# FFN up-projection: the high part of the normalised activations moves to fp16, with 16-bit weights, plus fp32r copies of it for the low-rank path

A Trainium2 kernel in raw Bass, reviewed for correctness before it was run.

## The reference

~~~python
import numpy as np
import jax
import jax.numpy as jnp
def _softmax(x, axis=-1):
    return jax.nn.softmax(x, axis=axis)
def _gelu(x):
    return jax.nn.gelu(x, approximate=True)
def _silu(x):
    return jax.nn.silu(x)
def _sigmoid(x):
    return jax.nn.sigmoid(x)
def _layernorm(x, axis=-1, eps=1e-05):
    m = jnp.mean(x, axis=axis, keepdims=True)
    v = jnp.var(x, axis=axis, keepdims=True)
    return (x - m) / jnp.sqrt(v + eps)
def _scatter_add(tgt, idx, src, axis=0):
    return tgt.at[idx].add(src)
def _segment_sum(src, seg, n):
    return jax.ops.segment_sum(src, seg, n)
kernel_name = 'mk_xattn_ffn_d1_seqx_r2_a4c3f5'
def setup_inputs(seed: int=0):
    np.random.seed(seed)
    _w = jnp.asarray
    def _rec_inputs():
        import jax
        import jax.numpy as jnp
        _rk = jax.random.key(seed)
        x = -0.0003929 + 0.9999 * jax.random.normal(jax.random.fold_in(_rk, 1), (16, 256, 512), jnp.float32)
        _lenS = 256 - jax.random.randint(jax.random.fold_in(_rk, 7), (16,), 0, max(1, 256 // 4) + 1, jnp.int32)
        _lenS2 = 256 - jax.random.randint(jax.random.fold_in(_rk, 8), (16,), 0, max(1, 256 // 4) + 1, jnp.int32)
        _ctx_768P = jax.random.normal(jax.random.fold_in(_rk, 11), (16, 16, 384), jnp.float32)
        _ctx_768c = jax.random.dirichlet(jax.random.fold_in(_rk, 511), 0.3 * jnp.ones((16,), jnp.float32), (16, 256))
        _ctx_768t = jnp.einsum('bsk,bkd->bsd', _ctx_768c, _ctx_768P)
        _ctx_768t = _ctx_768t * jax.lax.rsqrt(jnp.mean(jnp.square(_ctx_768t)) + 1e-12) * 0.953939
        ctx_768 = -7.36909e-05 + 0.999899 * (_ctx_768t + 0.3 * jax.random.normal(jax.random.fold_in(_rk, 611), (16, 256, 384), jnp.float32))
        return (x, ctx_768)
    x, ctx_768 = _rec_inputs()
    def _L0_xattn_setup():
        import jax, jax.numpy as jnp
        import numpy as np
        EPS = 1e-05
        def layernorm(x, g, b):
            mu = jnp.mean(x, axis=-1, keepdims=True)
            var = jnp.mean(jnp.square(x - mu), axis=-1, keepdims=True)
            return (x - mu) * jax.lax.rsqrt(var + EPS) * g + b
        key = jax.random.key(seed)
        ks = jax.random.split(key, 12)
        B, L1, L2 = (8, 1024, 1024)
        D1, D2, E = (512, 384, 512)
        s1, s2, se = (D1 ** (-0.5), D2 ** (-0.5), E ** (-0.5))
        return {'modality1': jax.random.normal(ks[0], (B, L1, D1), jnp.float32), 'modality2': jax.random.normal(ks[1], (B, L2, D2), jnp.float32), 'ln1_g': jnp.ones((D1,), jnp.float32), 'ln1_b': jnp.zeros((D1,), jnp.float32), 'ln2_g': jnp.ones((D2,), jnp.float32), 'ln2_b': jnp.zeros((D2,), jnp.float32), 'Wq': jax.random.normal(ks[2], (D1, E), jnp.float32) * s1, 'bq': jax.random.normal(ks[3], (E,), jnp.float32) * 0.01, 'Wk': jax.random.normal(ks[4], (D2, E), jnp.float32) * s2, 'bk': jax.random.normal(ks[5], (E,), jnp.float32) * 0.01, 'Wv': jax.random.normal(ks[6], (D2, E), jnp.float32) * s2, 'bv': jax.random.normal(ks[7], (E,), jnp.float32) * 0.01, 'Wo': jax.random.normal(ks[8], (E, D1), jnp.float32) * se, 'bo': jax.random.normal(ks[9], (D1,), jnp.float32) * 0.01}
    _L0_xattn_all = _L0_xattn_setup()
    _L0_xattn_in = {k: v for k, v in _L0_xattn_all.items() if k in ('ln1_g', 'ln1_b', 'ln2_g', 'ln2_b', 'Wq', 'bq', 'Wk', 'bk', 'Wv', 'bv', 'Wo', 'bo')}
    del _L0_xattn_all
    def _L0_ffn_setup():
        import jax, jax.numpy as jnp
        import numpy as np
        def _bitlinear(x, w_latent):
            scale = jax.lax.stop_gradient(jnp.clip(jnp.mean(jnp.abs(w_latent), axis=1, keepdims=True), 1e-05, None))
            tern = jnp.clip(jnp.round(w_latent / scale), -1.0, 1.0)
            w = w_latent + jax.lax.stop_gradient(tern - w_latent)
            return x @ (w * scale).T
        key = jax.random.key(seed)
        ks = jax.random.split(key, 6)
        dim, hidden, rank = (512, 2048, 16)
        B, S = (4, 2048)
        x = jax.random.normal(ks[0], (B, S, dim), dtype=jnp.float32)
        w_fc = 0.02 * jax.random.normal(ks[1], (hidden, dim), dtype=jnp.float32)
        w_proj = 0.02 * jax.random.normal(ks[2], (dim, hidden), dtype=jnp.float32)
        u = 0.02 * jax.random.normal(ks[3], (hidden, rank), dtype=jnp.float32)
        v = 0.02 * jax.random.normal(ks[4], (rank, dim), dtype=jnp.float32)
        fast_b = jax.random.normal(ks[5], (rank, rank), dtype=jnp.float32)
        gate = jnp.float32(0.05)
        return {'x': x, 'fast_b': fast_b, 'w_fc': w_fc, 'w_proj': w_proj, 'u': u, 'v': v, 'gate': gate}
    _L0_ffn_all = _L0_ffn_setup()
    _L0_ffn_in = {k: v for k, v in _L0_ffn_all.items() if k in ('fast_b', 'w_fc', 'w_proj', 'u', 'v', 'gate')}
    del _L0_ffn_all
    return {'x': x, 'ctx_768': ctx_768, 'L0_xattn_ln1_g': _L0_xattn_in['ln1_g'], 'L0_xattn_ln1_b': _L0_xattn_in['ln1_b'], 'L0_xattn_ln2_g': _L0_xattn_in['ln2_g'], 'L0_xattn_ln2_b': _L0_xattn_in['ln2_b'], 'L0_xattn_Wq': _L0_xattn_in['Wq'], 'L0_xattn_bq': _L0_xattn_in['bq'], 'L0_xattn_Wk': _L0_xattn_in['Wk'], 'L0_xattn_bk': _L0_xattn_in['bk'], 'L0_xattn_Wv': _L0_xattn_in['Wv'], 'L0_xattn_bv': _L0_xattn_in['bv'], 'L0_xattn_Wo': _L0_xattn_in['Wo'], 'L0_xattn_bo': _L0_xattn_in['bo'], 'L0_ffn_fast_b': _L0_ffn_in['fast_b'], 'L0_ffn_w_fc': _L0_ffn_in['w_fc'], 'L0_ffn_w_proj': _L0_ffn_in['w_proj'], 'L0_ffn_u': _L0_ffn_in['u'], 'L0_ffn_v': _L0_ffn_in['v'], 'L0_ffn_gate': _L0_ffn_in['gate']}
def reference(x, ctx_768, L0_xattn_ln1_g, L0_xattn_ln1_b, L0_xattn_ln2_g, L0_xattn_ln2_b, L0_xattn_Wq, L0_xattn_bq, L0_xattn_Wk, L0_xattn_bk, L0_xattn_Wv, L0_xattn_bv, L0_xattn_Wo, L0_xattn_bo, L0_ffn_fast_b, L0_ffn_w_fc, L0_ffn_w_proj, L0_ffn_u, L0_ffn_v, L0_ffn_gate):
    import jax
    import jax.numpy as jnp
    def _L0_xattn_ref(modality1, modality2, ln1_g, ln1_b, ln2_g, ln2_b, Wq, bq, Wk, bk, Wv, bv, Wo, bo):
        import jax, jax.numpy as jnp
        import numpy as np
        EPS = 1e-05
        def layernorm(x, g, b):
            mu = jnp.mean(x, axis=-1, keepdims=True)
            var = jnp.mean(jnp.square(x - mu), axis=-1, keepdims=True)
            return (x - mu) * jax.lax.rsqrt(var + EPS) * g + b
        E = Wq.shape[1]
        scaling = E ** (-0.5)
        x1 = layernorm(modality1, ln1_g, ln1_b)
        x2 = layernorm(modality2, ln2_g, ln2_b)
        q = x1 @ Wq + bq
        k = x2 @ Wk + bk
        v = x2 @ Wv + bv
        scores = jnp.einsum('bqe,bke->bqk', q, k) * scaling
        attn = jax.nn.softmax(scores, axis=-1)
        ctx = jnp.einsum('bqk,bke->bqe', attn, v)
        return ctx @ Wo + bo
    def _L0_ffn_ref(x, fast_b, w_fc, w_proj, u, v, gate):
        import jax, jax.numpy as jnp
        import numpy as np
        def _bitlinear(x, w_latent):
            scale = jax.lax.stop_gradient(jnp.clip(jnp.mean(jnp.abs(w_latent), axis=1, keepdims=True), 1e-05, None))
            tern = jnp.clip(jnp.round(w_latent / scale), -1.0, 1.0)
            w = w_latent + jax.lax.stop_gradient(tern - w_latent)
            return x @ (w * scale).T
        h = _bitlinear(x, w_fc) + gate * (x @ v.T @ fast_b.T @ u.T)
        r = jnp.maximum(h, 0.0)
        return _bitlinear(r * r, w_proj)
    x = x + _L0_xattn_ref(_layernorm(x, axis=-1), ctx_768, L0_xattn_ln1_g, L0_xattn_ln1_b, L0_xattn_ln2_g, L0_xattn_ln2_b, L0_xattn_Wq, L0_xattn_bq, L0_xattn_Wk, L0_xattn_bk, L0_xattn_Wv, L0_xattn_bv, L0_xattn_Wo, L0_xattn_bo)
    x = x + _L0_ffn_ref(_layernorm(x, axis=-1), L0_ffn_fast_b, L0_ffn_w_fc, L0_ffn_w_proj, L0_ffn_u, L0_ffn_v, L0_ffn_gate)
    return x
_drawn_inputs = setup_inputs
def setup_inputs(seed=0):
    import zlib
    import numpy as np
    out = dict(_drawn_inputs(seed))
    spreads = {'L0_xattn_ln1_g': (1.0, 0.2),
     'L0_xattn_ln1_b': (0.0, 0.524),
     'L0_xattn_ln2_g': (1.0, 0.2),
     'L0_xattn_ln2_b': (0.0, 0.1)}
    factors = {'L0_xattn_bq': 29.161,
     'L0_xattn_bk': 64.0,
     'L0_xattn_bv': 7.08,
     'L0_xattn_bo': 6.797,
     'L0_ffn_fast_b': 8.0,
     'L0_ffn_u': 8.0,
     'L0_ffn_v': 8.0}
    for name, (base, spread) in spreads.items():
        noise = np.random.default_rng([zlib.crc32(name.encode()), seed]).standard_normal(out[name].shape)
        drawn = base * np.exp(spread * noise) if base else spread * noise
        out[name] = jnp.asarray(drawn.astype(out[name].dtype))
    for name, factor in factors.items():
        out[name] = (out[name] * factor).astype(out[name].dtype)
    return out
~~~

## The kernel before

This version passed the check below.

Parts that the change does not touch are left out, as marked.

~~~python
from contextlib import ExitStack
import concourse.bass as bass
from concourse import mybir
P = 128
ALU = mybir.AluOpType
ACT = mybir.ActivationFunctionType
F32 = mybir.dt.float32
F32R = mybir.dt.float32r
BF16 = mybir.dt.bfloat16
FP16 = mybir.dt.float16
AX_X = mybir.AxisListType.X
HI, LO = 0, 1
STEP = 2.0 ** -24
EPS = 1e-5
TILES = 4
TOK = TILES * P
NFF = 16
GROUPS = 8
PIECES = 2 * NFF
FIRST_LATE = NFF - 3
ATTENTION = ([("n1T", t) for t in range(4)] + [("n2T", t) for t in range(4)]
             + [("t", 0), ("t", 1), ("t", 2), ("s", 0), ("s", 1), ("s", 2), ("pT", 0), ("s", 3), ("pT", 1),
                ("w", 0), ("w", 1), ("w", 2), ("a", 0), ("a", 1), ("a", 2), ("a", 3)])
FIRST = ATTENTION + [("x", 0), ("x", 1), ("x", 2), ("x", 3)]
BODY = [("L", 0)] + ATTENTION[8:]
# ... lines 26 to 36 left out
def n_full(b, unit):
    return count(b, unit)
def n_act(b, unit):
    return count(b, unit, on_act)
def n_dve(b, unit):
# ... lines 42 to 59 left out
BODY_ORDER = {
    "pe": (
        "down-:14 L:0 up:0 down-:15 up:1 up:2 up:3 down:0 t:0 t:1 t:2 down:1 up:4 down:2 s:0 s:1 up:5 s:2 pT:0 up:6 "
        "s:3 down:3 down:4 pT:1 up:7 w:0 w:1 down:5 w:2 up:8 a:0 a:1 up:9 a:2 down:6 a:3 down:7 up:10 up:11 down:8 "
        "up:12 down:9 up:13 down:10 up:14 down:11 up:15 down:12 down:13 "
    ).split(),
    "act": (
        "L:0 n1hi0 n1hi1 n1hi2 up:0 hi:0 up:1 n1hi3 up:2 t:0 hi:1 n2hi0 n2hi1 hi:2 up:3 t:1 n2:0 t:2 n2hi2 s:0 up:4 "
        "hi:3 n2:1 n2:2 s:1 hi:4 s:2 pT:0 up:5 n2:3 s:3 up:6 hi:5 pT:1 up:7 hi:6 w:0 w:1 w:2 up:8 hi:7 nx0+ up:9 hi:8 "
        "nx1+ hi:9 nx2+ xmove:8 xmove:13 up:10 xmove:10 xmove:12 xmove:14 xmove:9 up:11 xmove:15 hi:10 xmove:11 nx3+ "
        "hi:11 up:12 nc0+ xhi0 up:13 xhi1 xhi2 hi:12 hi:13 up:14 up:15 hi:14 nc1+ nc2+ hi:15 xhi3 nc3+ "
    ).split(),
    "dve": (
        "n1raw0 L:0 n1raw1 n1raw2 n1lo0 out01 sq:0 n1raw3 n1lo1 out23 lo:0 n1lo2 n1lo3 outsum01 sq:1 sq:2 n2raw0 t:0 "
        "outsum23 n2raw1 lo:1 n2lo0 n2lo1 lo:2 sq:3 n2raw2 t:1 t:2 n2lo2 s:0 s:1 sq:4 lo:3 s:2 n2:0 n2:1 sq:5 lo:4 "
        "n2:2 pT:0 s:3 sq:6 n2:3 pT:1 lo:5 xs01+ xs23+ w:0 w:1 lo:6 sq:7 w:2 a:0 a:1 lo:7 nX0 cs01+ sq:8 nX1 a:2 sq:9 "
        "a:3 nX2 nX3 lo:8 sq:10 cs23+ lo:9 sq:11 lo:10 xraw0 xraw1 lo:11 sq:12 xraw2 sq:13 xlo0 lo:12 lo:13 xlo1 xlo2 "
        "sq:14 sq:15 lo:14 xraw3 xlo3 lo:15 "
    ).split(),
    "pool": (
        "residual xs23+ a:0 a:1 a:2 a:3 cs23+ "
    ).split(),
}
FIRST_ORDER = {
    "pe": (
        "up:3 down:0 up:4 down:1 up:5 down:2 t:0 t:1 t:2 up:6 down:3 up:7 s:0 s:1 up:8 s:2 down:4 pT:0 s:3 up:9 pT:1 "
        "down:5 w:0 w:1 w:2 down:6 a:0 a:1 a:2 a:3 up:10 down:7 down:8 up:11 up:12 down:9 down:10 up:13 up:14 down:11 "
        "down:12 up:15 down:13 "
    ).split(),
    "act": (
# ... lines 90 to 92 left out
        "up:13 nc0+ nc1+ xhi0 hi:13 up:14 xhi1 hi:14 xhi2 xhi3 up:15 nc2+ hi:15 nc3+ "
    ).split(),
    "dve": (
        "n1raw0 sq:2 n1raw1 n1lo0 n1raw2 n1raw3 lo:2 sq:3 sq:4 n1lo1 n1lo2 n1lo3 t:0 lo:3 n2raw0 t:1 sq:5 n2raw1 "
        "n2lo0 n2raw2 t:2 n2lo1 lo:4 n2lo2 s:0 n2:0 lo:5 n2:1 s:1 n2:2 xs01+ s:2 sq:6 n2:3 pT:0 s:3 sq:7 lo:6 pT:1 "
        "sq:8 w:0 xs23+ w:1 w:2 cs01+ a:0 a:1 lo:7 lo:8 a:2 nX0 nX1 a:3 sq:9 sq:10 nX2 nX3 lo:9 lo:10 sq:11 cs23+ "
        "lo:11 sq:12 lo:12 sq:13 xraw0 xraw1 xlo0 xraw2 lo:13 sq:14 xraw3 lo:14 xlo1 xlo2 xlo3 sq:15 lo:15 "
    ).split(),
    "pool": (
        "residual xs23+ a:0 a:1 a:2 a:3 cs23+ "
    ).split(),
}
LAST_ORDER = {
    "pe": (
        "down-:14 L:0 down-:15 up:0 up:1 up:2 down:0 up:3 down:1 up:4 down:2 up:5 down:3 up:6 down:4 up:7 down:5 up:8 "
        "down:6 up:9 down:7 up:10 down:8 up:11 down:9 up:12 down:10 up:13 up:14 up:15 down:11 "
    ).split(),
    "act": (
        "L:0 up:0 hi:0 up:1 hi:1 up:2 hi:2 up:3 hi:3 up:4 hi:4 up:5 hi:5 up:6 hi:6 up:7 hi:7 up:8 hi:8 up:9 hi:9 "
# ... lines 112 to 128 left out
PROLOGUE = {
# ... lines 130 to 154 left out
        "invert:1 M:1 round:4 round:5 round:6 coacc M:2 round:7 cs01 n1T:0 n1T:1 cs23 abs:11 abs:15 invert:2 round:8 "
        "wvo:0 round:9 n1T:2 round:10 n1T:3 round:11 wvo:1 invert:3 round:12 wvo:2 n2T:0 round:13 n2T:1 co:0 round:14 "
        "round:15 residual:0 abs:19 n2T:2 M:3 n2T:3 invert:4 residual:1 round:16 uprep round:17 round:18 round:19 "
        "abs:23 residual:2 t:0 ulo invert:5 round:20 residual:3 round:21 fb:0 t:1 t:2 round:22 n2:0 round:23 abs:27 "
        "s:0 s:1 n2:1 invert:6 s:2 round:24 n2:2 round:25 pT:0 s:3 abs:31 n2:3 round:26 round:27 pT:1 B.xs01 B.xs23 "
        "w:0 w:1 invert:7 w:2 round:28 B.cs01 round:29 a:0 a:1 nX0 a:2 a:3 nX1 nX2 round:30 nX3 x:0 x:1 x:2 x:3 "
        "B.cs23 B.L:0 B.sq:0 round:31 B.lo:0 B.sq:1 B.lo:1 "
    ).split(),
    "pool": (
        "scale:0 tb xs23 scale:1 scale:2 cs23 scale:3 scale:4 scale:5 scale:6 scale:7 B.xs23 a:0 a:1 a:2 a:3 B.cs23 "
    ).split(),
}
def prologue_steps(engine):
    steps = []
    for word in PROLOGUE[engine]:
        b = 0 if word.startswith("B.") else -1
        kind, _, n = word.removeprefix("B.").partition(":")
        if kind in JOB_KINDS:
            steps.append((b, ("job", JOBS.index((kind, int(n))))))
# ... lines 174 to 176 left out
JOB_KINDS = ("wqT", "wkT", "M", "bq", "wvT", "wvo", "co", "fb")
JOBS = [(word.partition(":")[0], int(word.partition(":")[2])) for word in PROLOGUE["pe"]
        if word.partition(":")[0] in JOB_KINDS]
def mk_xattn_ffn(nc, x, ctx_768, ln1_g, ln1_b, ln2_g, ln2_b, Wq, bq, Wk, bk, Wv, bv, Wo, bo,
                 fast_b, w_fc, w_proj, u, v, gate, out):
    NB, S, D = x.shape
    DC = ctx_768.shape[2]
    E = Wq.shape[1]
    HID = w_fc.shape[0]
    RK = fast_b.shape[0]
    KD, KC, KE = D // P, DC // P, E // P
    NG = NB * S // TOK
    assert S == 256 and D == 512 and E == 512 and HID == NFF * P and RK == 16 and NG == GROUPS
    SM = float(E) ** -0.5
# ... lines 191 to 193 left out
    with ExitStack() as stack:
        def sb(name, shape, dt=F32, where=stack):
            return where.enter_context(nc.sbuf_tensor(name, shape, dt))
        def sem(name):
            return stack.enter_context(nc.semaphore(name))
# ... lines 199 to 207 left out
        NV = 2 * KD + 2 * KC + KE
# ... lines 209 to 231 left out
        LINE = 2048
# ... lines 233 to 235 left out
        M = sb("M", [P, 2, KD, DC], F32R)
# ... lines 237 to 242 left out
        FB = sb("FB", [P, KD, P], F32R)
# ... lines 244 to 267 left out
        g2row = g2_all[:, 0:DC]
        sb("below_n1T", [P, 2 * KD - 1, TOK], F32, setup)
        unat = sb("unat", [P, NFF, 8, RK], F32, setup)
        ones = sb("ones", [P, P], F32, setup)
        bvrep = sb("bvrep", [P, KE, P], F32, setup)
        u_s = sb("u_s", [P, NFF, RK], F32, setup)
        fbT4 = sb("fbT4", [RK, 4, RK], F32, setup)
        rounded = sb("rounded", [P, 8, D], FP16, setup)
        setup.close()
        def under(name, shape):
            with ExitStack() as below_it:
                return sb(name, shape, F32, below_it)
        raw_of = [None, under("odd_halves", [P, 2, KD, TOK])]
        odd = sb("odd_group", [P, 2, KD, TOK], F32R)
        x_blocks = under("x_blocks", [P, 4, TILES, KD, 32])
        n2T_raw = under("n2T_halves", [P, 2, KC, TOK])
        n2T = sb("n2T", [P, 2, KC, TOK], F32R)
        n1_blocks = under("n1_blocks", [P, 4, TILES, KD, 32])
        tT = sb("tT", [P, 2, KC, TOK], F32R)
        n2_blocks = under("n2_blocks", [P, 4, TILES, KC, 32])
        n1_rows = under("n1_rows", [P, TILES, D])
        pT = sb("pT", [P, 2, 2, 2, S], F32R)
        raw_of[0] = under("even_halves", [P, 2, KD, TOK])
        even = sb("even_group", [P, 2, KD, TOK], F32R)
        group_of = [even, odd]
        rbuf = sb("rbuf", [P, 2, TOK])
        qbuf = sb("qbuf", [P, 2, 2, TOK], F32R)
        x2b = sb("x2b", [P, TILES, D])
        x2 = [x2a, x2b]
        Wo_s = x2a
        banks = {n: stack.enter_context(nc.psum_tensor(n, [P, 512], F32))
                 for n in ("G0", "G1", "H0", "H1", "O0", "O1", "O2", "O3")}
        g2_full, g2_made = sem("ln2_gains_in_PSUM"), sem("ln2_gains_made")
# ... lines 301 to 334 left out
        in_var_made, in_rstd_made = sem("inputs_var_made"), sem("inputs_rstd_made")
        n1_made = sem("n1_made")
        n2_made = sem("n2_made")
        n2hi_made, n2lo_made = sem("n2_hi_made"), sem("n2_lo_made")
        xn_made = sem("xn_made")
        n1_moved, n2_moved, x_moved = sem("n1_blocks_moved"), sem("n2_blocks_moved"), sem("x_blocks_moved")
        n1raw_made, n1hi_made, n1lo_made = sem("n1T_raw_made"), sem("n1T_hi_made"), sem("n1T_lo_made")
        n2raw_made, n2Thi_made, n2Tlo_made = sem("n2T_raw_made"), sem("n2T_hi_made"), sem("n2T_lo_made")
        xraw_made, xhi_made, xlo_made = sem("xnT_raw_made"), sem("xnT_hi_made"), sem("xnT_lo_made")
        MOVES = 16 * 16
        res_made = sem("residual_made")
        up_full = sem("up_full")
        relu_made = sem("relu_made")
        square_made = sem("square_made")
        sqhi_made = sem("square_hi_made")
        sqlo_made = sem("square_lo_made")
        down_full = sem("down_full")
        y_made = sem("y_made")
        y_added = sem("y_added")
        last_added = sem("halves_of_the_last_tile_added")
        HALVES = (slice(0, D // 2), slice(D // 2, D))
# ... lines 356 to 360 left out
        def job_read(e, n):
            last = job_engines(n)[-1]
            e.wait_ge(job_act if last == "act" else job_dve, job_count(n, last))
        def run_bodies(steps, engine):
            early = prologue_steps(engine)
            for b, st in early:
                steps(b, [st])
            for b in range(NG):
                steps(b, body_steps(b, engine))
        block = stack.enter_context(nc.Block())
        FBp = FB[:, :, :].rearrange("p k (a h n) -> p k a h n", a=2, h=2)
        def fb_of(bank):
            return bank[:, 0:KD * 64].rearrange("p (k a n) -> p k a n", k=KD, a=2)
        unat4 = unat[:, :, :, :].rearrange("p n (i h) r -> p n i h r", h=2)
        u4 = u_s[:, :, :].unsqueeze(2).broadcast_to([P, NFF, 4, RK])
        def block_of(blocks, rows, i, q):
            return (blocks[32 * q:32 * q + 32, i, :, :, :].rearrange("p t k n -> p (t k) n"),
                    rows[32 * i:32 * i + 32, :, :].rearrange("p t (k n) -> p (t k) n", n=P)[:, :, 32 * q:32 * q + 32])
        def piece_place(j):
            if j < NFF:
                return fcT[:, :, j * P:(j + 1) * P]
            t, q = (j - NFF) // 4, (j - NFF) % 4
            return projT[:, 4 * q:4 * q + 4, t * P:(t + 1) * P]
# ... lines 384 to 394 left out
        def _(sp):
# ... lines 396 to 479 left out
            for n, cols in enumerate(HALVES):
                sp.wait_ge(last_added, n + 1)
                sp.dma_start(out_v[NG - 1, 1][:, D + cols.start:D + cols.stop], x2[1][:, 3, cols]).then_inc(stored, 16)
            sp.wait_ge(stored, 32 * (NG - 1) + 16 * (TILES + 1))
        @block.gpsimd
        def _(pool):
            nc.gpsimd.memset(ident[:, :], 0.0).then_inc(pool_own, 1)
            pool.wait_ge(pool_own, 1)
            nc.gpsimd.affine_select(out=ident[:, :], in_=ident[:, :], compare_op=ALU.not_equal, fill=1.0, base=0,
                                    pattern=[[-1, P]], channel_multiplier=1).then_inc(ident_made, 1)
            nc.gpsimd.memset(ones[:, :], 1.0).then_inc(ones_made, 1)
            nc.gpsimd.memset(mhalf[:, :], -0.5).then_inc(pool_own, 1)
            pool.wait_ge(ident_made, 1)
            nc.gpsimd.tensor_copy(identh[:, :], ident[:, :]).then_inc(identh_made, 1)
            for row in (bqrow, borow):
                nc.gpsimd.memset(row, 0.0).then_inc(rows_cleared, 1)
            pool.wait_ge(pool_own, 2)
            done = {"n": 2}
            def plink(ins):
                done["n"] += 1
                ins.then_inc(pool_own, 1)
                pool.wait_ge(pool_own, done["n"])
            def steps(b, todo, odd=None):
                g = b + 1
                par = 0 if b < 0 else (odd + 1) % 2 if odd is not None else (b + 1) % 2
                for st in todo:
                    roots = {"xs23": (0, xrs[:, :], xnm[:, :]), "cs23": (1, crs[:, :], cnm[:, :]),
                             "xs23+": (2, xrs[:, :], xnm[:, :]), "cs23+": (3, crs[:, :], cnm[:, :])}
                    if st in roots:
                        n, var, minus = roots[st]
                        pool.wait_ge(in_var_made, 2 * g + n + 1)
                        plink(nc.gpsimd.tensor_tensor(var, var, mhalf[:, :], ALU.pow))
                        nc.gpsimd.tensor_tensor(minus, minus, var, ALU.mult).then_inc(in_rstd_made, 1)
                    elif st[0] == "a":
                        t = st[1]
                        pool.wait_ge(var_made, TILES * g + t + 1)
                        nc.gpsimd.tensor_tensor(nrs[:, t:t + 1], nrs[:, t:t + 1], mhalf[:, 0:1], ALU.pow
                                                ).then_inc(rstd_made, 1)
                    elif st == "tb":
                        pool.wait_ge(job_dve, job_count(JOBS.index(("bq", 0)), "dve"))
                        for m in range(KC):
                            pool.wait_ge(wk_in[m], 16)
                            nc.gpsimd.tensor_tensor(x2a[:, m, :], Wk_s[:, m, :], x2a[:, KC, :], ALU.mult
                                                    ).then_inc(tb_products, 1)
                    elif st[0] == "scale":
                        j = st[1]
                        for engine, done_by in (("act", abs_done), ("dve", abs_by_dve)):
                            if sums_by(engine, 4 * j + 4):
                                pool.wait_ge(done_by, sums_by(engine, 4 * j + 4))
                        if j < 4:
                            sc = scf[:, 4 * j:4 * j + 4]
# ... lines 531 to 538 left out
                    elif st == "residual" or st[0] == "residual":
                        pool.wait_ge(x_in_s, 16 * (g + 1))
                        if b < 0:
                            pool.wait_ge(job_dve, job_count(JOBS.index(("co", 0)), "dve"))
                            pool.wait_ge(tb_made, KC)
                        elif b == 0:
                            pool.wait_ge(unat_made, 1)
                            pool.wait_ge(ut_full, 4)
                            pool.wait_ge(tern_turned, PIECES)
                        else:
                            pool.wait_ge(stored, 32 * b)
                        for t in range(TILES) if st == "residual" else st[1:]:
                            nc.gpsimd.tensor_tensor(x2[par][:, t, :], xb[:, t, :], crow[:, :],
                                                    ALU.add).then_inc(res_made, 1)
            run_bodies(steps, "pool")
            for t in range(3):
                pool.wait_ge(y_made, 4 * (NG - 1) + t + 1)
                nc.gpsimd.tensor_tensor(x2[1][:, t, :], x2[1][:, t, :], ybuf[t], ALU.add).then_inc(y_added, 1)
        @block.scalar
        def _(act):
# ... lines 559 to 563 left out
            def job(n):
# ... lines 565 to 569 left out
                if kind == "wqT":
                    nc.scalar.activation(WqT[:, :, c * P:(c + 1) * P], bank[:, :].rearrange("p (k n) -> p k n", k=KE),
                                         ACT.Copy).then_inc(job_act, 1)
                elif kind == "wvT":
                    nc.scalar.activation(WvT[:, :, c * P:(c + 1) * P], bank[:, :].rearrange("p (k n) -> p k n", k=KE),
                                         ACT.Copy).then_inc(job_act, 1)
                elif kind == "M":
                    act.wait_ge(vcols_made, 1)
# ... lines 578 to 583 left out
                elif kind == "fb":
                    nc.scalar.activation(FBp[:, :, :, HI, :], fb_of(bank), ACT.Copy).then_inc(job_act, 1)
            def unit(b, un):
                kind, t = un
# ... lines 588 to 592 left out
                if kind == "s":
                    if un == ("s", 0) and not (b <= 0):
                        act.wait_ge(y_added, 4 * b)
                    act.wait_ge(unit_dve, n_dve(b, un))
                    nc.scalar.activation(pbuf[:, t, :], bank[:, 0:S], ACT.Exp, bias=nmax[:, t:t + 1], scale=SM,
                                         accum_out=rowsum[:, t:t + 1]).then_inc(unit_act, 1)
                    return
                act.wait_ge(unit_full, n_full(b, un))
                if kind == "x":
                    nc.scalar.activation(group_of[0][:, HI, :, cols], wide, ACT.Copy).then_inc(unit_act, 1)
                elif kind == "L":
                    nc.scalar.activation(tstack[:, :], bank[:, :], ACT.Copy).then_inc(unit_act, 1)
                elif kind == "n1T":
                    if b < 0 and t == 0:
                        job_read(act, JOBS.index(("wkT", KC - 1)))
                    nc.scalar.activation(group_of[0][:, HI, :, cols], wide, ACT.Copy).then_inc(unit_act, 1)
                elif kind == "n2T":
                    if b < 0 and t == 0:
                        act.wait_ge(tb_products, KC)
                    nc.scalar.activation(n2T[:, HI, :, cols], wide[:, 0:KC, :], ACT.Copy).then_inc(unit_act, 1)
                elif kind == "t":
                    if b < 0 and t == 0:
                        act.wait_ge(tb_made, KC)
                    nc.scalar.activation(tT[:, HI, t, :], bank[:, :], ACT.Identity, bias=tbias[:, t:t + 1]
                                         ).then_inc(unit_act, 1)
                elif kind == "w":
                    nc.scalar.activation(tT[:, HI, t, :], bank[:, :], ACT.Copy).then_inc(unit_act, 1)
                elif kind == "pT":
                    nc.scalar.activation(pT[:, HI, t, :, :], bank[:, :].rearrange("p (j q) -> p j q", j=2),
                                         ACT.Copy).then_inc(unit_act, 1)
            def steps(b, todo, odd=None):
                for st in todo:
# ... lines 625 to 627 left out
                    elif kind == "up":
# ... lines 629 to 633 left out
                        nc.scalar.activation(rbuf[:, j % 2, :], banks[f"H{j % 2}"][:, :], ACT.Relu,
                                             scale=scf[:, j:j + 1]).then_inc(relu_made, 1)
                    elif kind == "hi":
                        act.wait_ge(square_made, NFF * b + j + 1)
# ... lines 638 to 643 left out
                    elif kind[:2] == "nx":
# ... lines 645 to 651 left out
                        nc.scalar.activation(nrm[:, t % 2, :] if g == 0 else n1_rows[:, t, :], xb[:, t, :], ACT.Identity,
                                             scale=xrs[:, t:t + 1], bias=xnm[:, t:t + 1]).then_inc(n1_made, 1)
                    elif kind[:4] == "n1hi":
                        k = int(kind[4])
                        raw, halves = raw_of[(b + 1) % 2], group_of[(b + 1) % 2]
                        act.wait_ge(n1raw_made, KD * b + k + 1)
                        nc.scalar.activation(halves[:, HI, k, :], raw[:, LO, k, :], ACT.Copy).then_inc(n1hi_made, 1)
                    elif kind[:4] == "n2hi":
                        k = int(kind[4])
                        act.wait_ge(n2raw_made, KC * b + k + 1)
                        nc.scalar.activation(n2T[:, HI, k, :], n2T_raw[:, LO, k, :], ACT.Copy).then_inc(n2Thi_made, 1)
                    elif kind[:3] == "xhi":
                        k = int(kind[3])
                        raw, halves = raw_of[(b + 1) % 2], group_of[(b + 1) % 2]
                        act.wait_ge(xraw_made, KD * b + k + 1)
                        nc.scalar.activation(halves[:, HI, k, :], raw[:, LO, k, :], ACT.Copy).then_inc(xhi_made, 1)
                    elif kind == "xmove":
                        act.wait_ge(xn_made, 4 * (b + 2))
                        act.wait_ge(unit_full, n_full(b, ("s", 3)))
                        act.dma_start(*block_of(x_blocks, x_rows, j // 4, j % 4)).then_inc(x_moved, 16)
                    elif kind[:2] == "nc":
                        t, g = int(kind[2]), b + 1 + (kind[-1] == "+")
                        if t == 0:
                            act.wait_ge(in_rstd_made, 2 * g + 2)
                        nc.scalar.activation(ctxb[:, t, :], ctxb[:, t, :], ACT.Identity, scale=crs[:, t:t + 1],
# ... lines 677 to 701 left out
                    elif kind == "vecs":
                        act.wait_ge(vrows_turned, 1)
                        nc.scalar.activation(vcols[:, :], banks["G1"][:, 0:NV], ACT.Copy).then_inc(vcols_made, 1)
                    elif kind == "g2":
                        act.wait_ge(g2_full, 1)
                        nc.scalar.activation(g2row, banks["G0"][:, 0:DC], ACT.Copy).then_inc(g2_made, 1)
                    elif kind == "uhi":
                        act.wait_ge(u_scaled, 1)
                        nc.scalar.activation(unat4[:, :, :, HI, :].bitcast(F32R), u4, ACT.Copy).then_inc(uhi_made, 1)
                    elif kind == "diag":
                        act.wait_ge(scales_made, 8)
# ... lines 713 to 728 left out
        def _(dve):
# ... lines 730 to 775 left out
            def unit(b, un):
# ... lines 777 to 786 left out
                if kind == "a":
# ... lines 788 to 791 left out
                                                   in1=here[:, t, :], op0=ALU.mult, op1=ALU.add
                                                   ).then_inc(unit_dve, 1)
                    dve.wait_ge(unit_dve, n_dve(b, un))
                    link_to_aggr(nc.vector.bn_stats(nst[:, t, :], here[:, t, :]))
                    link(nc.vector.bn_aggr(nmv[:, t, :], nst[:, t, :]))
                    nc.vector.tensor_scalar(nrs[:, t:t + 1], nmv[:, t, 1:2], EPS, None, ALU.add).then_inc(var_made, 1)
                    return
                dve.wait_ge(unit_act, n_act(b, un))
                if kind == "x":
                    nc.vector.tensor_tensor(group_of[0][:, LO, :, cols], wide, group_of[0][:, HI, :, cols], ALU.subtract
                                            ).then_inc(unit_dve, 1)
                elif kind == "L":
                    nc.vector.tensor_tensor(tstack[64:128, :], bank[64:128, :], tstack[64:128, :], ALU.subtract
                                            ).then_inc(unit_dve, 1)
                elif kind == "n1T":
                    nc.vector.tensor_tensor(group_of[0][:, LO, :, cols], wide, group_of[0][:, HI, :, cols], ALU.subtract
                                            ).then_inc(unit_dve, 1)
                elif kind == "n2T":
                    nc.vector.tensor_tensor(n2T[:, LO, :, cols], wide[:, 0:KC, :], n2T[:, HI, :, cols], ALU.subtract
# ... lines 811 to 818 left out
                elif kind == "pT":
                    nc.vector.tensor_tensor(pT[:, LO, t, :, :], bank[:, :].rearrange("p (j q) -> p j q", j=2),
                                            pT[:, HI, t, :, :], ALU.subtract).then_inc(unit_dve, 1)
                    link(nc.vector.reciprocal(rinv[:, 2 * t:2 * t + 2], rowsum[:, 2 * t:2 * t + 2]))
            cur = {"par": 0}
            def evacuate(g, t, cols=slice(0, D)):
                if g == NG - 1:
                    dve.wait_ge(down_full, NFF * g + NFF - 4 + t + 1)
# ... lines 827 to 832 left out
            def steps(b, todo, odd=None):
# ... lines 834 to 836 left out
                for st in todo:
# ... lines 838 to 840 left out
                    elif kind == "n2":
                        dve.wait_ge(n2hi_made, 4 * (b + 1) + j + 1)
                        rows = group_of[(b + 1) % 2]
                        nc.vector.tensor_tensor(rows[:, LO, j, 0:DC], ctxb[:, j, :], rows[:, HI, j, 0:DC],
                                                ALU.subtract).then_inc(n2lo_made, 1)
                    elif kind[:5] == "n1raw":
                        k = int(kind[5])
# ... lines 848 to 851 left out
                    elif kind[:4] == "n1lo":
# ... lines 853 to 855 left out
                        nc.vector.tensor_tensor(halves[:, LO, k, :], raw[:, LO, k, :], halves[:, HI, k, :],
                                                ALU.subtract).then_inc(n1lo_made, 1)
                    elif kind[:5] == "n2raw":
                        k = int(kind[5])
# ... lines 860 to 863 left out
                    elif kind[:4] == "n2lo":
                        k = int(kind[4])
                        dve.wait_ge(n2Thi_made, KC * b + k + 1)
                        nc.vector.tensor_tensor(n2T[:, LO, k, :], n2T_raw[:, LO, k, :], n2T[:, HI, k, :],
                                                ALU.subtract).then_inc(n2Tlo_made, 1)
                    elif kind[:4] == "xraw":
                        k = int(kind[4])
                        dve.wait_ge(x_moved, MOVES * (b + 1))
                        nc.vector.transpose(raw_of[(b + 1) % 2][:, LO, k, :],
                                            x_blocks[:, :, :, k, :].rearrange("p i t n -> p t i n")
                                            ).then_inc(xraw_made, 1)
                    elif kind[:3] == "xlo":
                        k = int(kind[3])
                        raw, halves = raw_of[(b + 1) % 2], group_of[(b + 1) % 2]
                        dve.wait_ge(xhi_made, KD * b + k + 1)
                        nc.vector.tensor_tensor(halves[:, LO, k, :], raw[:, LO, k, :], halves[:, HI, k, :],
                                                ALU.subtract).then_inc(xlo_made, 1)
                    elif kind == "job":
                        job(j)
                    elif kind == "bqacc":
                        acc = x2a[:, 0, :]
                        dve.wait_ge(vcols_made, 1)
                        dve.wait_ge(wq_in[0], 16)
                        dve.wait_ge(bq_in, 16)
                        link(nc.vector.scalar_tensor_tensor(out=acc, in0=Wq_s[:, 0, :], scalar=b1c[:, 0:1], in1=bqrow,
                                                            op0=ALU.mult, op1=ALU.add))
                        for k in range(1, KD):
# ... lines 891 to 893 left out
                            if k < KD - 1:
                                link(last)
                        last.then_inc(bq_summed, 1)
                    elif kind == "coacc":
                        acc = bvrep[:, :, :].rearrange("p k n -> p (k n)")
# ... lines 899 to 990 left out
        def _(pe):
            pe.wait_ge(ident_made, 1)
            def job(n):
# ... lines 994 to 1035 left out
                mm.then_inc(job_full, 1)
            def products(bank, pairs, first=True, last=True):
                for i, (w, m) in enumerate(pairs):
                    mm = pe.matmul(bank, w, m, start=(first and i == 0), stop=(last and i == len(pairs) - 1))
                return mm
            THREE = [(HI, HI), (HI, LO), (LO, HI)]
            def unit(b, un):
# ... lines 1043 to 1049 left out
                elif before:
                    if before[1][0] == "s":
                        pe.wait_ge(unit_act, n_act(*before))
                    else:
                        pe.wait_ge(unit_dve, n_dve(*before))
# ... lines 1055 to 1057 left out
                    pe.wait_ge(g2_made, 1)
                if kind in ("x", "n1T", "n2T"):
                    src, made = {"x": (nrm[:, t % 2, :], xn_made), "n1T": (nrm[:, t % 2, :], n1_made),
                                 "n2T": (ctxb[:, t, :], n2_made)}[kind]
                    pe.wait_ge(made, 4 * (b + 1) + t + 1)
                    for k in range(KC if kind == "n2T" else KD):
                        mm = pe.transpose(bank[:, k * P:(k + 1) * P], src[:, k * P:(k + 1) * P], ident[:, :])
                elif kind == "L":
                    xnT = group_of[b % 2]
                    if b == 0:
                        job_read(pe, JOBS.index(("fb", 0)))
                        pe.wait_ge(unit_act, n_act(-1, ("x", 3)))
                        products(bank[:, :], [(FB[:, k, :], xnT[:, HI, k, :]) for k in range(KD)], last=False)
                        pe.wait_ge(unit_dve, n_dve(-1, ("x", 3)))
                        mm = products(bank[:, :], [(FB[:, k, :], xnT[:, LO, k, :]) for k in range(KD)], first=False)
                    else:
                        pe.wait_ge(xhi_made, KD * b)
                        products(bank[:, :], [(FB[:, k, :], xnT[:, HI, k, :]) for k in range(KD)], last=False)
                        pe.wait_ge(xlo_made, KD * b)
                        mm = products(bank[:, :], [(FB[:, k, :], xnT[:, LO, k, :]) for k in range(KD)], first=False)
                elif kind == "t":
                    if b < 0 and t == 0:
                        job_read(pe, JOBS.index(("M", KD - 1)))
                    n1T = group_of[(b + 1) % 2]
                    if b < 0:
                        pe.wait_ge(unit_dve, n_dve(b, ("n1T", 3)))
                    else:
# ... lines 1085 to 1094 left out
                elif kind == "w":
# ... lines 1096 to 1098 left out
                    if t == 0 and b < 0:
                        pe.wait_ge(unit_dve, n_dve(b, ("pT", 0)))
                        products(bank[:, 0:S], [(n2rows[:, w, j, cols], pT[:, m, 0, j, :])
                                                for j in range(2) for w, m in THREE])
                        pe.wait_ge(unit_act, n_act(b, ("pT", 1)))
                        products(bank[:, S:2 * S], [(n2rows[:, w, 2 + j, cols], pT[:, HI, 1, j, :])
                                                    for j in range(2) for w in (HI, LO)], last=False)
# ... lines 1106 to 1115 left out
                elif kind == "pT":
                    pe.wait_ge(unit_act, n_act(b, ("s", 2 * t + 1)))
                    for j in range(2):
                        for q in range(2):
                            mm = pe.transpose(bank[:, j * S + q * P:j * S + (q + 1) * P],
                                              pbuf[:, 2 * t + q, j * P:(j + 1) * P], ident[:, :])
                elif kind == "a":
                    if t == 0 and b < 0:
                        job_read(pe, JOBS.index(("wvo", KC - 1)))
                        pe.wait_ge(unit_act, n_act(b, ("w", 2)))
                        products(bank[:, :], [(tT[:, HI, k, cols], Wvo[:, m, k, :]) for k in range(KC)
                                              for m in (HI, LO)], last=False)
# ... lines 1128 to 1153 left out
            def steps(b, todo, odd=None):
                for st in todo:
# ... lines 1156 to 1158 left out
                    elif kind == "job":
                        job(j)
                    elif kind == "up":
                        if b > 0 or j >= 2:
                            pe.wait_ge(relu_made, NFF * b + j - 1)
                        xnT = group_of[b % 2]
                        if b == 0:
                            piece_stored(pe, j)
                        for k in range(KD):
                            for h in (HI, LO):
                                pe.matmul(banks[f"H{j % 2}"][:, :], fcT[:, k, j * P:(j + 1) * P], xnT[:, h, k, :],
                                          start=(k == 0 and h == HI), stop=False)
                        if j == 0:
                            pe.wait_ge(unit_dve, n_dve(b, ("L", 0)))
                            if b == 0:
                                pe.wait_ge(ut_stored, 4)
                        pe.matmul(banks[f"H{j % 2}"][:, :], uT[:, j * P:(j + 1) * P], tstack[:, :],
                                  start=False, stop=True).then_inc(up_full, 1)
                    elif kind == "down":
                        down(b, j)
                    elif kind == "down-":
                        down(b - 1, j)
                    elif kind == "turn":
                        pe.wait_ge(rounded_made, j + 1)
                        if j == 0:
                            pe.wait_ge(identh_made, 1)
# ... lines 1185 to 1192 left out
                    elif kind == "vecs":
                        pe.wait_ge(vrows_in, 16 * 5)
                        pe.transpose(banks["G1"][:, 0:NV], vrows[:, :], ident[0:NV, 0:NV]).then_inc(vrows_turned, 1)
                        for k in range(KC):
                            row = 2 * KD + k
# ... lines 1198 to 1223 left out
_INS = ['x', 'ctx_768', 'L0_xattn_ln1_g', 'L0_xattn_ln1_b', 'L0_xattn_ln2_g', 'L0_xattn_ln2_b', 'L0_xattn_Wq',
        'L0_xattn_bq', 'L0_xattn_Wk', 'L0_xattn_bk', 'L0_xattn_Wv', 'L0_xattn_bv', 'L0_xattn_Wo', 'L0_xattn_bo',
        'L0_ffn_fast_b', 'L0_ffn_w_fc', 'L0_ffn_w_proj', 'L0_ffn_u', 'L0_ffn_v', 'L0_ffn_gate']
_OUTS = [((16, 256, 512), 'float32')]
def kernel(**inputs):
# ... lines 1229 to 1234 left out
    for name in _INS:
        a = _np.ascontiguousarray(inputs[name])
        arrays[f"in_{name}_dram"] = a
        args.append(nc.dram_tensor(f"in_{name}_dram", a.shape, _mybir.dt.from_np(a.dtype), kind="ExternalInput").ap())
    for i, (shape, dtype) in enumerate(_OUTS):
        dt = _mybir.dt.from_np(_np.dtype(dtype))
        args.append(nc.dram_tensor(f"out_{i}_dram", shape, dt, kind="ExternalOutput").ap())
# ... lines 1242 to 1246 left out
~~~

## The change

The up-projection's high pass is meant to run on 16-bit operands. The high part of the normalised activations is rounded to fp16, and the ternary weights are read as the upper bf16 half of each `fcT` word, while the low pass stays in fp32r. The low-rank unit `L` still needs fp32r, so GpSimd widens the fp16 rows into free quarters of the two group buffers and signals `xhi32_made`. A few late ACT and DVE steps are reordered so that the last high row is ready sooner.

~~~diff
--- before.py
+++ after.py
@@ -66,19 +66,19 @@
     "act": (
         "L:0 n1hi0 n1hi1 n1hi2 up:0 hi:0 up:1 n1hi3 up:2 t:0 hi:1 n2hi0 n2hi1 hi:2 up:3 t:1 n2:0 t:2 n2hi2 s:0 up:4 "
         "hi:3 n2:1 n2:2 s:1 hi:4 s:2 pT:0 up:5 n2:3 s:3 up:6 hi:5 pT:1 up:7 hi:6 w:0 w:1 w:2 up:8 hi:7 nx0+ up:9 hi:8 "
         "nx1+ hi:9 nx2+ xmove:8 xmove:13 up:10 xmove:10 xmove:12 xmove:14 xmove:9 up:11 xmove:15 hi:10 xmove:11 nx3+ "
-        "hi:11 up:12 nc0+ xhi0 up:13 xhi1 xhi2 hi:12 hi:13 up:14 up:15 hi:14 nc1+ nc2+ hi:15 xhi3 nc3+ "
+        "hi:11 up:12 nc0+ xhi0 up:13 xhi1 xhi2 hi:12 hi:13 up:14 up:15 hi:14 xhi3 nc1+ hi:15 nc2+ nc3+ "
     ).split(),
     "dve": (
         "n1raw0 L:0 n1raw1 n1raw2 n1lo0 out01 sq:0 n1raw3 n1lo1 out23 lo:0 n1lo2 n1lo3 outsum01 sq:1 sq:2 n2raw0 t:0 "
         "outsum23 n2raw1 lo:1 n2lo0 n2lo1 lo:2 sq:3 n2raw2 t:1 t:2 n2lo2 s:0 s:1 sq:4 lo:3 s:2 n2:0 n2:1 sq:5 lo:4 "
         "n2:2 pT:0 s:3 sq:6 n2:3 pT:1 lo:5 xs01+ xs23+ w:0 w:1 lo:6 sq:7 w:2 a:0 a:1 lo:7 nX0 cs01+ sq:8 nX1 a:2 sq:9 "
         "a:3 nX2 nX3 lo:8 sq:10 cs23+ lo:9 sq:11 lo:10 xraw0 xraw1 lo:11 sq:12 xraw2 sq:13 xlo0 lo:12 lo:13 xlo1 xlo2 "
-        "sq:14 sq:15 lo:14 xraw3 xlo3 lo:15 "
+        "sq:14 sq:15 xraw3 lo:14 xlo3 lo:15 "
     ).split(),
     "pool": (
-        "residual xs23+ a:0 a:1 a:2 a:3 cs23+ "
+        "residual xs23+ a:0 a:1 a:2 a:3 cs23+ x32:0 x32:1 x32:2 x32:3 "
     ).split(),
 }
 FIRST_ORDER = {
     "pe": (
@@ -98,9 +98,9 @@
         "sq:8 w:0 xs23+ w:1 w:2 cs01+ a:0 a:1 lo:7 lo:8 a:2 nX0 nX1 a:3 sq:9 sq:10 nX2 nX3 lo:9 lo:10 sq:11 cs23+ "
         "lo:11 sq:12 lo:12 sq:13 xraw0 xraw1 xlo0 xraw2 lo:13 sq:14 xraw3 lo:14 xlo1 xlo2 xlo3 sq:15 lo:15 "
     ).split(),
     "pool": (
-        "residual xs23+ a:0 a:1 a:2 a:3 cs23+ "
+        "residual xs23+ a:0 a:1 a:2 a:3 cs23+ x32:0 x32:1 x32:2 x32:3 "
     ).split(),
 }
 LAST_ORDER = {
     "pe": (
@@ -160,9 +160,9 @@
         "w:0 w:1 invert:7 w:2 round:28 B.cs01 round:29 a:0 a:1 nX0 a:2 a:3 nX1 nX2 round:30 nX3 x:0 x:1 x:2 x:3 "
         "B.cs23 B.L:0 B.sq:0 round:31 B.lo:0 B.sq:1 B.lo:1 "
     ).split(),
     "pool": (
-        "scale:0 tb xs23 scale:1 scale:2 cs23 scale:3 scale:4 scale:5 scale:6 scale:7 B.xs23 a:0 a:1 a:2 a:3 B.cs23 "
+        "scale:0 tb xs23 scale:1 scale:2 cs23 scale:3 scale:4 scale:5 scale:6 scale:7 B.xs23 a:0 a:1 a:2 a:3 x32:0 x32:1 x32:2 x32:3 B.cs23 "
     ).split(),
 }
 def prologue_steps(engine):
     steps = []
@@ -273,12 +273,13 @@
         u_s = sb("u_s", [P, NFF, RK], F32, setup)
         fbT4 = sb("fbT4", [RK, 4, RK], F32, setup)
         rounded = sb("rounded", [P, 8, D], FP16, setup)
         setup.close()
-        def under(name, shape):
+        def under(name, shape, dt=F32):
             with ExitStack() as below_it:
-                return sb(name, shape, F32, below_it)
+                return sb(name, shape, dt, below_it)
         raw_of = [None, under("odd_halves", [P, 2, KD, TOK])]
+        hi16_of = [None, under("odd_hi16", [P, KD, TOK], FP16)]
         odd = sb("odd_group", [P, 2, KD, TOK], F32R)
         x_blocks = under("x_blocks", [P, 4, TILES, KD, 32])
         n2T_raw = under("n2T_halves", [P, 2, KC, TOK])
         n2T = sb("n2T", [P, 2, KC, TOK], F32R)
@@ -287,8 +288,9 @@
         n2_blocks = under("n2_blocks", [P, 4, TILES, KC, 32])
         n1_rows = under("n1_rows", [P, TILES, D])
         pT = sb("pT", [P, 2, 2, 2, S], F32R)
         raw_of[0] = under("even_halves", [P, 2, KD, TOK])
+        hi16_of[0] = under("even_hi16", [P, KD, TOK], FP16)
         even = sb("even_group", [P, 2, KD, TOK], F32R)
         group_of = [even, odd]
         rbuf = sb("rbuf", [P, 2, TOK])
         qbuf = sb("qbuf", [P, 2, 2, TOK], F32R)
@@ -340,8 +342,9 @@
         n1_moved, n2_moved, x_moved = sem("n1_blocks_moved"), sem("n2_blocks_moved"), sem("x_blocks_moved")
         n1raw_made, n1hi_made, n1lo_made = sem("n1T_raw_made"), sem("n1T_hi_made"), sem("n1T_lo_made")
         n2raw_made, n2Thi_made, n2Tlo_made = sem("n2T_raw_made"), sem("n2T_hi_made"), sem("n2T_lo_made")
         xraw_made, xhi_made, xlo_made = sem("xnT_raw_made"), sem("xnT_hi_made"), sem("xnT_lo_made")
+        xhi32_made = sem("xnT_hi_made_for_the_low_rank_passes")
         MOVES = 16 * 16
         res_made = sem("residual_made")
         up_full = sem("up_full")
         relu_made = sem("relu_made")
@@ -370,8 +373,11 @@
         block = stack.enter_context(nc.Block())
         FBp = FB[:, :, :].rearrange("p k (a h n) -> p k a h n", a=2, h=2)
         def fb_of(bank):
             return bank[:, 0:KD * 64].rearrange("p (k a n) -> p k a n", k=KD, a=2)
+        fc16 = fcT[:, :, :].bitcast(BF16).rearrange("p k (n h) -> p k n h", h=2)[:, :, :, 1]
+        def xhi32(g, k):
+            return group_of[(g + 1) % 2 if k < 2 else g % 2][:, HI, 2 + k % 2, :]
         unat4 = unat[:, :, :, :].rearrange("p n (i h) r -> p n i h r", h=2)
         u4 = u_s[:, :, :].unsqueeze(2).broadcast_to([P, NFF, 4, RK])
         def block_of(blocks, rows, i, q):
             return (blocks[32 * q:32 * q + 32, i, :, :, :].rearrange("p t k n -> p (t k) n"),
@@ -509,8 +515,16 @@
                         n, var, minus = roots[st]
                         pool.wait_ge(in_var_made, 2 * g + n + 1)
                         plink(nc.gpsimd.tensor_tensor(var, var, mhalf[:, :], ALU.pow))
                         nc.gpsimd.tensor_tensor(minus, minus, var, ALU.mult).then_inc(in_rstd_made, 1)
+                    elif st[0] == "x32":
+                        k = st[1]
+                        if b < 0:
+                            pool.wait_ge(unit_act, n_act(b, ("x", 3)))
+                            pool.wait_ge(rounded_made, 28)
+                        else:
+                            pool.wait_ge(xhi_made, KD * b + k + 1)
+                        nc.gpsimd.tensor_copy(xhi32(g, k), hi16_of[g % 2][:, k, :]).then_inc(xhi32_made, 1)
                     elif st[0] == "a":
                         t = st[1]
                         pool.wait_ge(var_made, TILES * g + t + 1)
                         nc.gpsimd.tensor_tensor(nrs[:, t:t + 1], nrs[:, t:t + 1], mhalf[:, 0:1], ALU.pow
@@ -598,9 +612,9 @@
                                          accum_out=rowsum[:, t:t + 1]).then_inc(unit_act, 1)
                     return
                 act.wait_ge(unit_full, n_full(b, un))
                 if kind == "x":
-                    nc.scalar.activation(group_of[0][:, HI, :, cols], wide, ACT.Copy).then_inc(unit_act, 1)
+                    nc.scalar.activation(hi16_of[0][:, :, cols], wide, ACT.Copy).then_inc(unit_act, 1)
                 elif kind == "L":
                     nc.scalar.activation(tstack[:, :], bank[:, :], ACT.Copy).then_inc(unit_act, 1)
                 elif kind == "n1T":
                     if b < 0 and t == 0:
@@ -661,11 +675,11 @@
                         act.wait_ge(n2raw_made, KC * b + k + 1)
                         nc.scalar.activation(n2T[:, HI, k, :], n2T_raw[:, LO, k, :], ACT.Copy).then_inc(n2Thi_made, 1)
                     elif kind[:3] == "xhi":
                         k = int(kind[3])
-                        raw, halves = raw_of[(b + 1) % 2], group_of[(b + 1) % 2]
                         act.wait_ge(xraw_made, KD * b + k + 1)
-                        nc.scalar.activation(halves[:, HI, k, :], raw[:, LO, k, :], ACT.Copy).then_inc(xhi_made, 1)
+                        nc.scalar.activation(hi16_of[(b + 1) % 2][:, k, :], raw_of[(b + 1) % 2][:, LO, k, :], ACT.Copy
+                                             ).then_inc(xhi_made, 1)
                     elif kind == "xmove":
                         act.wait_ge(xn_made, 4 * (b + 2))
                         act.wait_ge(unit_full, n_full(b, ("s", 3)))
                         act.dma_start(*block_of(x_blocks, x_rows, j // 4, j % 4)).then_inc(x_moved, 16)
@@ -797,9 +811,9 @@
                     nc.vector.tensor_scalar(nrs[:, t:t + 1], nmv[:, t, 1:2], EPS, None, ALU.add).then_inc(var_made, 1)
                     return
                 dve.wait_ge(unit_act, n_act(b, un))
                 if kind == "x":
-                    nc.vector.tensor_tensor(group_of[0][:, LO, :, cols], wide, group_of[0][:, HI, :, cols], ALU.subtract
+                    nc.vector.tensor_tensor(group_of[0][:, LO, :, cols], wide, hi16_of[0][:, :, cols], ALU.subtract
                                             ).then_inc(unit_dve, 1)
                 elif kind == "L":
                     nc.vector.tensor_tensor(tstack[64:128, :], bank[64:128, :], tstack[64:128, :], ALU.subtract
                                             ).then_inc(unit_dve, 1)
@@ -875,9 +889,9 @@
                     elif kind[:3] == "xlo":
                         k = int(kind[3])
                         raw, halves = raw_of[(b + 1) % 2], group_of[(b + 1) % 2]
                         dve.wait_ge(xhi_made, KD * b + k + 1)
-                        nc.vector.tensor_tensor(halves[:, LO, k, :], raw[:, LO, k, :], halves[:, HI, k, :],
+                        nc.vector.tensor_tensor(halves[:, LO, k, :], raw[:, LO, k, :], hi16_of[(b + 1) % 2][:, k, :],
                                                 ALU.subtract).then_inc(xlo_made, 1)
                     elif kind == "job":
                         job(j)
                     elif kind == "bqacc":
@@ -1063,17 +1077,17 @@
                     for k in range(KC if kind == "n2T" else KD):
                         mm = pe.transpose(bank[:, k * P:(k + 1) * P], src[:, k * P:(k + 1) * P], ident[:, :])
                 elif kind == "L":
                     xnT = group_of[b % 2]
+                    highs = [(FB[:, k, :], xhi32(b, k)) for k in range(KD)]
+                    pe.wait_ge(xhi32_made, KD * (b + 1))
                     if b == 0:
                         job_read(pe, JOBS.index(("fb", 0)))
-                        pe.wait_ge(unit_act, n_act(-1, ("x", 3)))
-                        products(bank[:, :], [(FB[:, k, :], xnT[:, HI, k, :]) for k in range(KD)], last=False)
+                        products(bank[:, :], highs, last=False)
                         pe.wait_ge(unit_dve, n_dve(-1, ("x", 3)))
                         mm = products(bank[:, :], [(FB[:, k, :], xnT[:, LO, k, :]) for k in range(KD)], first=False)
                     else:
-                        pe.wait_ge(xhi_made, KD * b)
-                        products(bank[:, :], [(FB[:, k, :], xnT[:, HI, k, :]) for k in range(KD)], last=False)
+                        products(bank[:, :], highs, last=False)
                         pe.wait_ge(xlo_made, KD * b)
                         mm = products(bank[:, :], [(FB[:, k, :], xnT[:, LO, k, :]) for k in range(KD)], first=False)
                 elif kind == "t":
                     if b < 0 and t == 0:
@@ -1164,11 +1178,12 @@
                         xnT = group_of[b % 2]
                         if b == 0:
                             piece_stored(pe, j)
                         for k in range(KD):
-                            for h in (HI, LO):
-                                pe.matmul(banks[f"H{j % 2}"][:, :], fcT[:, k, j * P:(j + 1) * P], xnT[:, h, k, :],
-                                          start=(k == 0 and h == HI), stop=False)
+                            pe.matmul(banks[f"H{j % 2}"][:, :], fc16[:, k, j * P:(j + 1) * P], hi16_of[b % 2][:, k, :],
+                                      start=(k == 0), stop=False)
+                            pe.matmul(banks[f"H{j % 2}"][:, :], fcT[:, k, j * P:(j + 1) * P], xnT[:, LO, k, :],
+                                      start=False, stop=False)
                         if j == 0:
                             pe.wait_ge(unit_dve, n_dve(b, ("L", 0)))
                             if b == 0:
                                 pe.wait_ge(ut_stored, 4)
~~~

## The check

The check is the build for the chip, then a run in the instruction-level simulator with its race detector on. The run must end, and the outputs must be finite and agree with the reference within bounds. The ways it can end:

A. it passes
B. a data race: two accesses to the same memory (SBUF, PSUM or DRAM) that nothing orders, a PSUM bank conflict among them
C. a semaphore race: a wait that different increments can meet, or an increment or clear that is not ordered with a wait and can change what the wait sees
D. deadlock or hang: instructions wait on each other for ever, whether the build finds the cycle, the simulator stops, or the run times out
E. NaN or inf turns up in an output or on the way
F. wrong values: finite, but they differ from the reference by more than the check allows
G. a read of memory that was never written or still holds another tile's data, or an access out of bounds
H. the build refuses the kernel: no space, an operand or instruction that the hardware rules do not allow, or a check of the builder such as low-precision accumulation
I. the chip stops the program with an error

## The review, before the run

**Layout.** `under(...)` frees its tensor at once, so `odd_halves`, `odd_hi16` and `odd_group` share a base. A group buffer is 16 KiB per partition, with HI at 0–8K and LO at 8–16K. `hi16` takes 4·512·2 = 4 KiB, which is HI rows 0 and 1. `xhi32(g, k)` uses only HI rows 2 and 3 (4–8K): the other group's for k<2, its own for k≥2. So `hi16`, the widened rows and LO are disjoint within a buffer.

**Widened rows, written in body b for g=b+1.**
- For k<2 they land in `group_of[b%2][HI,2..3]`, which held group b's rows 2 and 3. Only `L` of body b read those.
- Pool waits `xhi_made, KD * b + k + 1`. ACT issues that `xhi` after its own `L:0`, which waited for `unit_full`. `up` of body b meanwhile reads only 0–4K and 8–16K of that buffer.
- For k≥2 they land in `group_of[(b+1)%2][HI,2..3]`, the old n1T and n2 rows. `xhi` follows `xraw`, `x_moved`, `xn_made` and the `w` and `a` units, so those reads are finished.
- In body b+1, `n1hi2` and `n1hi3` overwrite the k<2 rows. ACT order is `L:0 n1hi0 n1hi1 n1hi2`, so `L` has read them. `n1raw0` runs ahead of `L:0` on DVE but touches only LO.

**Prologue.** k<2 goes to `odd[HI,2..3]` while weight pieces are still being rounded. The guards are `unit_act` for `("x", 3)` and `rounded_made, 28`. The ring's declaration is not shown. Odd is the 16 KiB that no earlier prologue unit overwrites, which fits eight 2 KiB slots. Rows 2 and 3 would then last hold pieces 26 and 27, so 28 is the exact count. The abs reads of those pieces precede `scale:6` on Pool itself. k≥2 goes to even, whose n2 rows the `w` units have already consumed. This inferred layout deserves the least trust.

**`hi16` lifetime.** ACT writes it. DVE `xlo` waits `xhi_made`; prologue `x` waits `unit_act`. PE reaches `up` only after `L`, which waits `xhi32_made`, and Pool waited for ACT's writes, so the dropped direct wait is covered. The next overwrite, `n1hi0/1`, follows ACT's `up:15` and Pool's copies.

**Counts.** The prologue gives 4 and bodies 0–6 give 4 each, 32 in total. `L` waits `KD * (b + 1)`, at most 32 in body 7. Only Pool increments the semaphore.

**Deadlock.**
- In the prologue, `B.cs23` now follows `x32`. DVE's `B.cs23` already came after `x:3`, so ACT could not have needed its result before `x:3`.
- Rounds up to 30 already preceded DVE's `x:3`, which `L` waited for before, so the wait for 28 adds no cycle.
- In bodies 1–6 Pool's next `residual` already waits `stored, 32*b`, so x32 ahead of it closes no loop.
- In the new tail, `xraw3` follows `sq:15`, which needs ACT's `up:15`. ACT's `xhi3` comes after `up:15 hi:14`. DVE's `lo:14` needs only `hi:14`. No cycle.

**Numerics.** Layernorm outputs are bounded by about 22.6, so fp16 does not overflow. fp16 has 11 significant bits and LO is computed against the stored fp16 value, so the pair stays near fp32. Ternary weights, even scaled by 2^-24, are exact in the upper 16 bits, and index `1` of `(n h)` selects that half.

**Accumulation.** `start=(k == 0)` sits on the first `fc16` matmul only. The `uT` matmul still closes the group, and the bank waits are unchanged.

**Build.** The `fc16` slice starts 2 bytes into a word, which the Trainium skill's "SBUF — State Buffer" page allows for bf16. Its step of 2 is within the fast-weight-load range on the "TensorE: Matmul & The Clock Gate" page. The shown text does not settle three things: a bf16 stationary with an fp16 moving operand, a size-changing `bitcast`, and GpSimd writing fp32r. Neither matmul operand is fp32 alone, so the mix looks legal. One more semaphore should fit. The new tensors overlay existing space.

Chances: A 79%, B 5%, C 1%, D 2%, E 1%, F 3%, G 1%, H 7%, I 1%.

Forecast: A

## The result

The version passed the check. It also gave the right result on a Trainium2 chip.

## Which parts matter

Each of these was run through the same check:

- the change without its part at lines 513 to 602 (from `elif st[0] == "a":`) of the kernel before: failed with a data race ("RaceCondition: Single-core race (core 0) / WRITE(even_group) without proper synchronization with prior op READ(even_hi16) which is DVE instruction #170, but this WRITE is only synchronized with DVE instructions through #167. / Prior Instruction I-2835 : DVE TensorTensor wait:S[unit_act]>=21 out=[dt.float32r@even_group_set+2048:[[4096, 128], [512, 4], [1, 128]]] in=[dt.float32@G0_set:[[512, 128], [1, 512]], dt.float16@even_hi16_set:[[2048, 128], [512, 4], [1, 128]]] op=AluOpType.subtract  update:S[unit_dve]++1")
- the change without its part at lines 665 to 879 (from `raw, halves = raw_of[(b + 1) % 2], group_of[(b + 1) % 2]`) of the kernel before: failed with a data race ("RaceCondition: Single-core race (core 0) / WRITE(even_hi16) without proper synchronization with prior op READ(even_group) which is DVE instruction #170, but this WRITE is only synchronized with DVE instructions through #166. / Prior Instruction I-2903 : DVE TensorTensor wait:S[unit_act]>=21 out=[dt.float32r@even_group_set+2048:[[4096, 128], [512, 4], [1, 128]]] in=[dt.float32@G0_set:[[512, 128], [1, 512]], dt.float32r@even_group_set:[[4096, 128], [512, 4], [1, 128]]] op=AluOpType.subtract  update:S[unit_dve]++1")
- the change without its part at lines 1067 to 1170 (from `if b == 0:`) of the kernel before: read memory that it had not written, or went out of bounds ("RuntimeError: Attempt to read data for sbuf tensor even_group (id: 81) accessed memory that's potentially conflicting with /   - even_hi16 (line 196, ")

## Why

Three views share one base address per group: the 16 KiB fp32 `raw_of` view, the new 4 KiB fp16 `hi16_of` view and the 16 KiB fp32r group buffer. The change holds because every user of the high part moved together to the new view or to the fp32r copies taken from it, and because each of the three parts of the buffer has its own order.

**Byte ranges.** `hi16` fills 0–4 KiB, which is HI rows 0 and 1. `xhi32` uses only HI rows 2 and 3 through `[:, HI, 2 + k % 2, :]`, and LO starts at 8 KiB. Widening `k` into HI row `k` would have put the copies of rows 0 and 1 on top of the 4 KiB that hold the fp16 source: row 0's copy over fp16 rows 0 and 1, row 1's over fp16 rows 2 and 3 (not run).

**Prologue `x` units.** `hi16_of[0][:, :, cols]` on ACT and `hi16_of[0][:, :, cols]` on DVE use the same view, so different tiles are different bytes. In fp16, tile 0 of row 0 is bytes 0–255 and tile 1 is bytes 256–511. ACT may therefore write a later tile while DVE still reads an earlier one.

Two runs decide this. With the part at lines 513 to 602 left out, which also removes Pool's `x32` branch, ACT writes `even_group` and DVE reads `even_hi16`. The report is a race against the DVE subtract with `wait:S[unit_act]>=21` and output offset 2048, which is the first column tile. By offsets, fp32 tile 2 of row 0 (bytes 1024–1535) meets fp16 tile 0 of row 1 (bytes 1024–1279).

With lines 665 to 879 left out, the views are swapped and the same DVE instruction #170 is named. There, fp16 tile 1 of row 0 (256–511) meets the fp32 read of tile 0 (0–511). The printed text does not name the writing instruction, so the pairing of tiles is arithmetic, not report.

**PE side.** With lines 1067 to 1170 left out, `L` and `up` still read `xnT[:, HI, k, :]`. The simulator refused the read of `even_group` as conflicting with `even_hi16`. PE thus had to take `highs` from `xhi32` and the `up` operand from `hi16_of[b % 2]`.

**Replaced wait.** `L` now opens with `pe.wait_ge(xhi32_made, KD * (b + 1))`. Pool gives 4 in the prologue and 4 in each of bodies 0 to 6, 32 in all, and body 7 waits for 32. Each copy was preceded by Pool's wait on ACT's fp16 write, so `up`, which comes after `L` on PE, is ordered after those writes too. `KD * b` would let `L` run before its copies (not run).

**Prologue copy.** Each `x` unit writes one column tile of all four rows, so waiting for `("x", 3)` is right for every `k`; waiting for tile `k` would not be (not run). `rounded_made, 28` fits an assumed eight-slot ring of 2 KiB pieces under `odd`, whose slots 2 and 3 would last hold pieces 26 and 27. No such declaration is printed (the printed `rounded` has 1 KiB slots), and no smaller number was run.

**Rewriting.** In body b+1, ACT's `n1hi2` and `n1hi3` overwrite the widened rows of `k < 2`. ACT passes `L:0` first, and that waits for `unit_full`. `n1hi0` and `n1hi1` overwrite `hi16`, and ACT's `up:15` of the body before has already waited for `up_full`.

**Numbers.** `LO` is computed by subtracting the stored fp16 value, so its rounding error goes into the low pass. Ternary weights survive in the upper bf16 half. Index 0 of the pair would read the low half and lose the high pass (not run).

The left-out runs all fail on mixed views. They do not test the wait counts, the reordered ACT and DVE words, or the place of `x32` before `B.cs23`. For those there are only the passing run, the chip result and the argument above.

## On a chip

The version also gave the right result on a Trainium2 chip, so the bf16-by-fp16 matmul and the GpSimd copy into fp32r are shown there for these inputs. The simulator pass alone would have left them open. This rests on the stated chip result; nothing shown covers other inputs or timings.

## The review in hindsight

The forecast was right. The deciding step was the byte map: "`hi16`, the widened rows and LO are disjoint within a buffer", followed by tracing each later overwrite back to `L` or `up:15`. The count of 32 against `KD * (b + 1)` and the transitive cover for `up` were also correct.

One step was missing, though it did no harm. The lifetime paragraph says "ACT writes it" and "prologue `x` waits `unit_act`", but never checks ACT's write of a later `x` tile against DVE's read of an earlier one. By the offsets, that pair is what two of the runs reported once the views were mixed, though the printed text names only the DVE read. It is safe in the full change because both engines slice the same fp16 view by `cols`.

The 28 was derived from an assumed ring under `odd` and was marked as the least trusted place. The pass agrees with it but does not prove it is the exact bound.

## What to carry to other kernels

When tensors of different dtypes share one address range, work out each access in bytes: column tiles that are disjoint in one view can overlap when writer and reader use different views. Move every producer and consumer together, to the new view or to a copy taken from it; here each of three partial moves failed, two as races and one as a refused read. When a direct wait is replaced by a wait on a copy, check that the copying engine itself waited for the original write, and count its increments over every trip.
